# Skip-term matmul moved to the head of each scan accumulation; last batch's gating and output projection started earlier and split in two

A Trainium2 kernel in raw Bass, reviewed for correctness before it was run.

## The reference

~~~python
import numpy as np
import jax
import jax.numpy as jnp
def _softmax(x, axis=-1):
    return jax.nn.softmax(x, axis=axis)
def _gelu(x):
    return jax.nn.gelu(x, approximate=True)
def _silu(x):
    return jax.nn.silu(x)
def _sigmoid(x):
    return jax.nn.sigmoid(x)
def _layernorm(x, axis=-1, eps=1e-05):
    m = jnp.mean(x, axis=axis, keepdims=True)
    v = jnp.var(x, axis=axis, keepdims=True)
    return (x - m) / jnp.sqrt(v + eps)
def _scatter_add(tgt, idx, src, axis=0):
    return tgt.at[idx].add(src)
def _segment_sum(src, seg, n):
    return jax.ops.segment_sum(src, seg, n)
kernel_name = 'mk_adaln_attn_ffn_d1_seqx_r4_ac83b5'
def setup_inputs(seed: int=0):
    np.random.seed(seed)
    _w = jnp.asarray
    def _rec_inputs():
        import jax
        import jax.numpy as jnp
        _rk = jax.random.key(seed)
        x = -0.0002071 + 1 * jax.random.normal(jax.random.fold_in(_rk, 1), (2, 1024, 256), jnp.float32)
        _lenS = 1024 - jax.random.randint(jax.random.fold_in(_rk, 7), (2,), 0, max(1, 1024 // 4) + 1, jnp.int32)
        _lenS2 = 1024 - jax.random.randint(jax.random.fold_in(_rk, 8), (2,), 0, max(1, 1024 // 4) + 1, jnp.int32)
        cond_8 = jax.random.uniform(jax.random.fold_in(_rk, 11), (2, 8), jnp.float32, 0.0, 0.983423)
        return (x, cond_8)
    x, cond_8 = _rec_inputs()
    def _L0_cond_setup():
        import jax, jax.numpy as jnp
        import numpy as np
        R = 16
        ALPHA = 32.0
        SCALING = ALPHA / R
        key = jax.random.key(seed)
        ks = jax.random.split(key, 6)
        B, T, C, O, E = (16, 375, 256, 256, 8)
        x = jax.random.normal(ks[0], (B, T, C), dtype=jnp.float32)
        w = jax.random.uniform(ks[1], (B, E), dtype=jnp.float32)
        W_base = jax.random.normal(ks[2], (O, C), dtype=jnp.float32) * 0.02
        b_base = jax.random.normal(ks[3], (O,), dtype=jnp.float32) * 0.02
        As = jax.random.normal(ks[4], (E, R, C), dtype=jnp.float32) * 0.02
        Bs = jax.random.normal(ks[5], (E, O, R), dtype=jnp.float32) * 0.02
        return {'x': x, 'w': w, 'W_base': W_base, 'b_base': b_base, 'As': As, 'Bs': Bs}
    _L0_cond_all = _L0_cond_setup()
    _L0_cond_in = {k: v for k, v in _L0_cond_all.items() if k in ('W_base', 'b_base', 'As', 'Bs')}
    del _L0_cond_all
    def _L0_attn_setup():
        import jax, jax.numpy as jnp
        import numpy as np
        D_MODEL = 256
        D_INNER = 2 * D_MODEL
        D_STATE = 16
        D_CONV = 4
        DT_RANK = (D_MODEL + 15) // 16
        B, L = (1, 512)
        def _causal_depthwise_conv(x, w, b):
            xp = jnp.pad(x, ((0, 0), (D_CONV - 1, 0), (0, 0)))
            y = b[None, None, :]
            for k in range(D_CONV):
                y = y + xp[:, k:k + x.shape[1], :] * w[None, None, :, k]
            return y
        def _selective_scan(x, dt, Bm, Cm, A, D):
            dA = jnp.exp(dt[..., None] * A)
            dBx = (dt * x)[..., None] * Bm[:, :, None, :]
            def step(h, inputs):
                dA_t, dBx_t, C_t = inputs
                h = dA_t * h + dBx_t
                y = jnp.einsum('bdn,bn->bd', h, C_t)
                return (h, y)
            h0 = jnp.zeros((x.shape[0], x.shape[2], A.shape[1]), x.dtype)
            xs = (jnp.swapaxes(dA, 0, 1), jnp.swapaxes(dBx, 0, 1), jnp.swapaxes(Cm, 0, 1))
            _, ys = jax.lax.scan(step, h0, xs)
            return jnp.swapaxes(ys, 0, 1) + x * D[None, None, :]
        def _mamba_dir(h, in_proj_w, conv_w, conv_b, x_proj_w, dt_proj_w, dt_proj_b, A_log, D, out_proj_w):
            xz = h @ in_proj_w.T
            x, z = (xz[..., :D_INNER], xz[..., D_INNER:])
            x = jax.nn.silu(_causal_depthwise_conv(x, conv_w, conv_b))
            x_dbl = x @ x_proj_w.T
            dt = jax.nn.softplus(x_dbl[..., :DT_RANK] @ dt_proj_w.T + dt_proj_b)
            Bm = x_dbl[..., DT_RANK:DT_RANK + D_STATE]
            Cm = x_dbl[..., DT_RANK + D_STATE:]
            A = -jnp.exp(A_log)
            y = _selective_scan(x, dt, Bm, Cm, A, D)
            y = y * jax.nn.silu(z)
            return y @ out_proj_w.T
        key = jax.random.key(seed)
        ks = jax.random.split(key, 16)
        s = 0.02
        inp = {}
        inp['hidden_states'] = jax.random.normal(ks[0], (B, L, D_MODEL), jnp.float32)
        inp['in_proj_w'] = jax.random.normal(ks[1], (2 * D_INNER, D_MODEL), jnp.float32) * s
        inp['out_proj_w'] = jax.random.normal(ks[2], (D_MODEL, D_INNER), jnp.float32) * s
        for tag, off in (('f', 3), ('r', 9)):
            inp[f'conv_w_{tag}'] = jax.random.normal(ks[off + 0], (D_INNER, D_CONV), jnp.float32) * 0.3
            inp[f'conv_b_{tag}'] = jax.random.normal(ks[off + 1], (D_INNER,), jnp.float32) * 0.02
            inp[f'x_proj_w_{tag}'] = jax.random.normal(ks[off + 2], (DT_RANK + 2 * D_STATE, D_INNER), jnp.float32) * s
            inp[f'dt_proj_w_{tag}'] = jax.random.normal(ks[off + 3], (D_INNER, DT_RANK), jnp.float32) * DT_RANK ** (-0.5)
            inp[f'dt_proj_b_{tag}'] = jnp.log(jnp.expm1(jnp.full((D_INNER,), 0.01, jnp.float32)))
            inp[f'A_log_{tag}'] = jnp.log(jnp.broadcast_to(jnp.arange(1, D_STATE + 1, dtype=jnp.float32), (D_INNER, D_STATE)))
            inp[f'D_{tag}'] = jnp.ones((D_INNER,), jnp.float32)
        return inp
    _L0_attn_all = _L0_attn_setup()
    _L0_attn_in = {k: v for k, v in _L0_attn_all.items() if k in ('in_proj_w', 'out_proj_w', 'conv_w_f', 'conv_b_f', 'x_proj_w_f', 'dt_proj_w_f', 'dt_proj_b_f', 'A_log_f', 'D_f', 'conv_w_r', 'conv_b_r', 'x_proj_w_r', 'dt_proj_w_r', 'dt_proj_b_r', 'A_log_r', 'D_r')}
    del _L0_attn_all
    def _L0_cond2_setup():
        import jax, jax.numpy as jnp
        import numpy as np
        key = jax.random.key(seed)
        k1, k2, k3, k4, k5 = jax.random.split(key, 5)
        B, N, T, O, G = (32, 64, 256, 256, 8)
        x = jax.random.normal(k1, (B, N, T), dtype=jnp.float32)
        y = jax.random.uniform(k2, (B, G), dtype=jnp.float32)
        weight = jax.random.normal(k3, (G, O, T), dtype=jnp.float32) * (1.0 / np.sqrt(T))
        mask = jax.random.uniform(k4, (O, T), dtype=jnp.float32)
        bias = jax.random.normal(k5, (O,), dtype=jnp.float32)
        return {'x': x, 'y': y, 'weight': weight, 'mask': mask, 'bias': bias}
    _L0_cond2_all = _L0_cond2_setup()
    _L0_cond2_in = {k: v for k, v in _L0_cond2_all.items() if k in ('weight', 'mask', 'bias')}
    del _L0_cond2_all
    def _L0_ffn_setup():
        import jax, jax.numpy as jnp
        import numpy as np
        B, T, D = (1, 256, 256)
        E, S, H = (8, 2, 1024)
        key = jax.random.key(seed)
        kx, kg, k1, k2, k3 = jax.random.split(key, 5)
        X = jax.random.normal(kx, (B, T, D), jnp.float32)
        Wg = jax.random.normal(kg, (D, E), jnp.float32) * 0.02
        bg = jnp.zeros((E,), jnp.float32)
        W1 = jax.random.normal(k1, (E, D, H), jnp.float32) * 0.02
        W3 = jax.random.normal(k3, (E, D, H), jnp.float32) * 0.02
        W2 = jax.random.normal(k2, (E, H, D), jnp.float32) * 0.02
        return {'X': X, 'Wg': Wg, 'bg': bg, 'W1': W1, 'W2': W2, 'W3': W3}
    _L0_ffn_all = _L0_ffn_setup()
    _L0_ffn_in = {k: v for k, v in _L0_ffn_all.items() if k in ('Wg', 'bg', 'W1', 'W2', 'W3')}
    del _L0_ffn_all
    return {'x': x, 'cond_8': cond_8, 'L0_cond_W_base': _L0_cond_in['W_base'], 'L0_cond_b_base': _L0_cond_in['b_base'], 'L0_cond_As': _L0_cond_in['As'], 'L0_cond_Bs': _L0_cond_in['Bs'], 'L0_attn_in_proj_w': _L0_attn_in['in_proj_w'], 'L0_attn_out_proj_w': _L0_attn_in['out_proj_w'], 'L0_attn_conv_w_f': _L0_attn_in['conv_w_f'], 'L0_attn_conv_b_f': _L0_attn_in['conv_b_f'], 'L0_attn_x_proj_w_f': _L0_attn_in['x_proj_w_f'], 'L0_attn_dt_proj_w_f': _L0_attn_in['dt_proj_w_f'], 'L0_attn_dt_proj_b_f': _L0_attn_in['dt_proj_b_f'], 'L0_attn_A_log_f': _L0_attn_in['A_log_f'], 'L0_attn_D_f': _L0_attn_in['D_f'], 'L0_attn_conv_w_r': _L0_attn_in['conv_w_r'], 'L0_attn_conv_b_r': _L0_attn_in['conv_b_r'], 'L0_attn_x_proj_w_r': _L0_attn_in['x_proj_w_r'], 'L0_attn_dt_proj_w_r': _L0_attn_in['dt_proj_w_r'], 'L0_attn_dt_proj_b_r': _L0_attn_in['dt_proj_b_r'], 'L0_attn_A_log_r': _L0_attn_in['A_log_r'], 'L0_attn_D_r': _L0_attn_in['D_r'], 'L0_cond2_weight': _L0_cond2_in['weight'], 'L0_cond2_mask': _L0_cond2_in['mask'], 'L0_cond2_bias': _L0_cond2_in['bias'], 'L0_ffn_Wg': _L0_ffn_in['Wg'], 'L0_ffn_bg': _L0_ffn_in['bg'], 'L0_ffn_W1': _L0_ffn_in['W1'], 'L0_ffn_W2': _L0_ffn_in['W2'], 'L0_ffn_W3': _L0_ffn_in['W3']}
def reference(x, cond_8, L0_cond_W_base, L0_cond_b_base, L0_cond_As, L0_cond_Bs, L0_attn_in_proj_w, L0_attn_out_proj_w, L0_attn_conv_w_f, L0_attn_conv_b_f, L0_attn_x_proj_w_f, L0_attn_dt_proj_w_f, L0_attn_dt_proj_b_f, L0_attn_A_log_f, L0_attn_D_f, L0_attn_conv_w_r, L0_attn_conv_b_r, L0_attn_x_proj_w_r, L0_attn_dt_proj_w_r, L0_attn_dt_proj_b_r, L0_attn_A_log_r, L0_attn_D_r, L0_cond2_weight, L0_cond2_mask, L0_cond2_bias, L0_ffn_Wg, L0_ffn_bg, L0_ffn_W1, L0_ffn_W2, L0_ffn_W3):
    import jax
    import jax.numpy as jnp
    def _L0_cond_ref(x, w, W_base, b_base, As, Bs):
        import jax, jax.numpy as jnp
        import numpy as np
        R = 16
        ALPHA = 32.0
        SCALING = ALPHA / R
        out = jnp.einsum('btc,oc->bto', x, W_base) + b_base
        h = jnp.einsum('btc,erc->bter', x, As)
        lora = jnp.einsum('bter,eor,be->bto', h, Bs, w)
        return out + lora * SCALING
    def _L0_attn_ref(hidden_states, in_proj_w, out_proj_w, conv_w_f, conv_b_f, x_proj_w_f, dt_proj_w_f, dt_proj_b_f, A_log_f, D_f, conv_w_r, conv_b_r, x_proj_w_r, dt_proj_w_r, dt_proj_b_r, A_log_r, D_r):
        import jax, jax.numpy as jnp
        import numpy as np
        D_MODEL = 256
        D_INNER = 2 * D_MODEL
        D_STATE = 16
        D_CONV = 4
        DT_RANK = (D_MODEL + 15) // 16
        B, L = (1, 512)
        def _causal_depthwise_conv(x, w, b):
            xp = jnp.pad(x, ((0, 0), (D_CONV - 1, 0), (0, 0)))
            y = b[None, None, :]
            for k in range(D_CONV):
                y = y + xp[:, k:k + x.shape[1], :] * w[None, None, :, k]
            return y
        def _selective_scan(x, dt, Bm, Cm, A, D):
            dA = jnp.exp(dt[..., None] * A)
            dBx = (dt * x)[..., None] * Bm[:, :, None, :]
            def step(h, inputs):
                dA_t, dBx_t, C_t = inputs
                h = dA_t * h + dBx_t
                y = jnp.einsum('bdn,bn->bd', h, C_t)
                return (h, y)
            h0 = jnp.zeros((x.shape[0], x.shape[2], A.shape[1]), x.dtype)
            xs = (jnp.swapaxes(dA, 0, 1), jnp.swapaxes(dBx, 0, 1), jnp.swapaxes(Cm, 0, 1))
            _, ys = jax.lax.scan(step, h0, xs)
            return jnp.swapaxes(ys, 0, 1) + x * D[None, None, :]
        def _mamba_dir(h, in_proj_w, conv_w, conv_b, x_proj_w, dt_proj_w, dt_proj_b, A_log, D, out_proj_w):
            xz = h @ in_proj_w.T
            x, z = (xz[..., :D_INNER], xz[..., D_INNER:])
            x = jax.nn.silu(_causal_depthwise_conv(x, conv_w, conv_b))
            x_dbl = x @ x_proj_w.T
            dt = jax.nn.softplus(x_dbl[..., :DT_RANK] @ dt_proj_w.T + dt_proj_b)
            Bm = x_dbl[..., DT_RANK:DT_RANK + D_STATE]
            Cm = x_dbl[..., DT_RANK + D_STATE:]
            A = -jnp.exp(A_log)
            y = _selective_scan(x, dt, Bm, Cm, A, D)
            y = y * jax.nn.silu(z)
            return y @ out_proj_w.T
        out_fwd = _mamba_dir(hidden_states, in_proj_w, conv_w_f, conv_b_f, x_proj_w_f, dt_proj_w_f, dt_proj_b_f, A_log_f, D_f, out_proj_w)
        h_rev = jnp.flip(hidden_states, axis=1)
        out_rev = _mamba_dir(h_rev, in_proj_w, conv_w_r, conv_b_r, x_proj_w_r, dt_proj_w_r, dt_proj_b_r, A_log_r, D_r, out_proj_w)
        return out_fwd + jnp.flip(out_rev, axis=1)
    def _L0_cond2_ref(x, y, weight, mask, bias):
        import jax, jax.numpy as jnp
        import numpy as np
        masked_w = weight * mask[None, :, :]
        w_bot = jnp.einsum('bg,got->bot', y, masked_w)
        return jnp.einsum('bnt,bot->bno', x, w_bot) + bias
    def _L0_ffn_ref(X, Wg, bg, W1, W2, W3):
        import jax, jax.numpy as jnp
        import numpy as np
        B, T, D = (1, 256, 256)
        E, S, H = (8, 2, 1024)
        logits = jnp.einsum('btd,de->bte', X, Wg) + bg
        topv, topi = jax.lax.top_k(logits, S)
        w = jax.nn.softmax(topv, axis=-1)
        xs = X[:, :, None, :] * w[..., None]
        out = X
        for e in range(E):
            h = jax.nn.silu(jnp.einsum('btsd,dh->btsh', xs, W1[e])) * jnp.einsum('btsd,dh->btsh', xs, W3[e])
            y = jnp.einsum('btsh,hd->btsd', h, W2[e])
            mask = (topi == e)[..., None]
            out = out + jnp.where(mask, y, 0.0).sum(axis=2)
        return out
    x = x + _L0_attn_ref(_L0_cond_ref(x, cond_8, L0_cond_W_base, L0_cond_b_base, L0_cond_As, L0_cond_Bs), L0_attn_in_proj_w, L0_attn_out_proj_w, L0_attn_conv_w_f, L0_attn_conv_b_f, L0_attn_x_proj_w_f, L0_attn_dt_proj_w_f, L0_attn_dt_proj_b_f, L0_attn_A_log_f, L0_attn_D_f, L0_attn_conv_w_r, L0_attn_conv_b_r, L0_attn_x_proj_w_r, L0_attn_dt_proj_w_r, L0_attn_dt_proj_b_r, L0_attn_A_log_r, L0_attn_D_r)
    x = x + _L0_ffn_ref(_L0_cond2_ref(x, cond_8, L0_cond2_weight, L0_cond2_mask, L0_cond2_bias), L0_ffn_Wg, L0_ffn_bg, L0_ffn_W1, L0_ffn_W2, L0_ffn_W3)
    return x
_drawn_inputs = setup_inputs
def setup_inputs(seed=0):
    import zlib
    import numpy as np
    out = dict(_drawn_inputs(seed))
    spreads = {'L0_attn_dt_proj_b_f': (-4.600166320800781, 0.2),
     'L0_attn_D_f': (1.0, 0.2),
     'L0_attn_dt_proj_b_r': (-4.600166320800781, 0.2),
     'L0_attn_D_r': (1.0, 0.2),
     'L0_ffn_bg': (0.0, 0.1)}
    factors = {}
    for name, (base, spread) in spreads.items():
        noise = np.random.default_rng([zlib.crc32(name.encode()), seed]).standard_normal(out[name].shape)
        drawn = base * np.exp(spread * noise) if base else spread * noise
        out[name] = jnp.asarray(drawn.astype(out[name].dtype))
    for name, factor in factors.items():
        out[name] = (out[name] * factor).astype(out[name].dtype)
    return out
~~~

## The kernel before

This version passed the check below.

Parts that the change does not touch are left out, as marked.

~~~python
from contextlib import ExitStack
import numpy as np
import concourse.bass as bass
from concourse import mybir
F = mybir.dt.float32
I32 = mybir.dt.int32
U32 = mybir.dt.uint32
ALU = mybir.AluOpType
ACT = mybir.ActivationFunctionType
AX = mybir.AxisListType
NB, T, C = 2, 1024, 256
DI, NS, RK, KC = 512, 16, 16, 4
XD = RK + 2 * NS
E, H = 8, 1024
NTT = NB * T // 128
NT = (2 * NB * T + E * 127) // 128
PAD = KC - 1
LAG = 3
MOST = 2
class Sig:
    def __init__(self, sem, step):
        self.sem, self.step, self.n = sem, step, 0
class Queue:
    def __init__(self):
        self.items, self.seen = [], {}
    def do(self, fn, *waits, sig=None):
        need = []
        for w in waits:
            if w is None:
                continue
            s, v = w
            if self.seen.get(id(s), 0) < v:
                self.seen[id(s)] = v
                need.append((s.sem, v))
        self.items.append((need, fn, sig))
        if sig is None:
            return None
        sig.n += sig.step
        return (sig, sig.n)
    def emit(self, eng):
        for need, fn, sig in self.items:
            for s, v in need:
                eng.wait_ge(s, v)
            ins = fn(eng) if fn is not None else None
            if sig is not None:
                ins.then_inc(sig.sem, sig.step)
def build(nc, d, out):
    ctx = ExitStack()
    with ctx:
        def sb(name, shape, dt=F):
            return ctx.enter_context(nc.sbuf_tensor(name, shape, dt))
        class Arena:
# ... lines 53 to 63 left out
        def S(name, dma=False):
            if name not in sigs:
                sigs[name] = Sig(ctx.enter_context(nc.semaphore("s_" + name)), 16 if dma else 1)
            return sigs[name]
        def D(name):
            return S(name, True)
        PE, DV, AC, GP, SP = Queue(), Queue(), Queue(), Queue(), Queue()
        Y = [ctx.enter_context(nc.psum_tensor(f"ps_y{j}", [128, T], F)) for j in range(2)]
        PA = ctx.enter_context(nc.psum_tensor("ps_da", [128, T], F))
        P2 = [ctx.enter_context(nc.psum_tensor(f"ps{i}", [128, 512], F)) for i in range(2)]
        PS = [t[:, h * 512:h * 512 + 512] for t in Y + [PA] for h in range(2)] + P2
        X_dram = nc.dram_tensor("X_scratch", (NB * T, C), F, kind="Internal").ap()
        bc_dram = nc.dram_tensor("bc_scratch", (NB * 2, 2 * NS, T), F, kind="Internal").ap()
        NR, NH = 3, 5
        arena = sb("arena", [128, 43 * T + 8 * PAD])
        am = Arena(arena)
        X = [am.view(2, T) for _ in range(NB)]
        xp = am.view(4, T + 2 * PAD)
        xc = [am.view(4, T) for _ in range(2)]
        dt, du, ya = am.view(4, T), am.view(4, T), am.view(4, T)
        sc1 = am.view(2, T)
        ring = am.view(NR, 2, T)
        dA1, hh = am.view(T), am.view(NH, T)
        xd = am.view(T)
        xd, rows = xd[0:XD, :], xd[64:65, 0:128 + C + E]
        first = Arena(ring.rearrange("p a b t -> p (a b t)"))
        asm, bst, bss, wbT = first.view(C), first.view(C), first.view(NB, C), first.view(2, C)
        ident = sb("ident", [128, 128])
        wrep = sb("wrep", [128, NB])
        wmT = sb("wmT", [128, NB, 2, C])
# ... lines 94 to 100 left out
        dtb = sb("dtb", [128, 2, 4])
        Al = sb("Al", [128, 2, 4, NS])
        An = sb("An", [128, 2, 4, NS])
        Dd = sb("Dd", [128, 2, 4])
        wg = sb("wg", [128, 2, E])
        condb = sb("condb", [128, NB, E])
        wbot = sb("wbot", [128, NB, 2, C])
        stg = sb("stg", [128, 2, 2, C])
        diag = sb("diag", [128, 4, 128])
        mx = sb("mx", [128, NTT, E])
        mi = sb("mi", [128, NTT, E], U32)
        early = [(wrep, "wrep"), (bst, "BsT"), (asm, "As2"), (wbT, "WbT")]
        early_x = [(bb, "bb"), (X[0], "xT0")]
        loads = [(cw, "cw"), (cb, "cb"), (xpT, "xpT"), (dtT, "dtT"), (dtb, "dtb"), (Al, "Al"), (Dd, "Dd"),
                 (ident, "ident"), (condb, "condb"), (wg, "wg"), (rows, "rows"), (opT, "opT")]
        def whole(t):
            return t[tuple(slice(None) for _ in t.shape)]
        t_w0 = t_w = t_x0 = None
        for dst, k in early:
            t_w0 = SP.do(lambda e, dst=dst, k=k: e.dma_start(whole(dst), d[k]), sig=D("w0"))
# ... lines 121 to 123 left out
        for dst, k in loads:
            t_w = SP.do(lambda e, dst=dst, k=k: e.dma_start(whole(dst), d[k]), sig=D("w"))
        t_dump = GP.do(lambda e: e.memset(xp[:, 0, PAD:PAD + C], 0.0), sig=S("dz"))
        t_dump = SP.do(lambda e: e.dma_start(out[NB * T:, :], xp[:, 0, PAD:PAD + C]), t_dump, sig=D("dump"))
        t_bss = None
        for b in range(NB):
            t_bss = DV.do(lambda e, b=b: e.tensor_scalar(bss[:, b, :], bst[:, :], wrep[:, b:b + 1], 2.0,
                                                         ALU.mult, ALU.mult), t_w0, sig=S("bss"))
        t_A1 = AC.do(lambda e: e.activation(An[:, :, :, :], Al[:, :, :, :], ACT.Exp), t_w, sig=S("A"))
        t_wm = None
        for b in range(NB):
            t_p = None
            for k in range(2):
                t_p = PE.do(lambda e, b=b, k=k: e.matmul(PS[b][:, k * C:(k + 1) * C], asm[:, k * 128:k * 128 + 128],
                                                         bss[:, b, :], start=True, stop=True), t_w0, t_bss, sig=S("pwm"))
            t_wm = DV.do(lambda e, b=b: e.tensor_tensor(wmT[:, b, :, :], PS[b][:, :].rearrange("p (k o) -> p k o", k=2),
                                                        wbT[:, :, :], ALU.add), t_p, sig=S("wm"))
        t_A = DV.do(lambda e: e.tensor_scalar(An[:, :, :, :], An[:, :, :, :], -1.0, None, ALU.mult), t_A1, sig=S("An"))
        GP.do(lambda e: e.memset(xp[:, :, 0:PAD], 0.0))
        t_pad = GP.do(lambda e: e.memset(xp[:, :, PAD + T:], 0.0), sig=S("pad"))
        t_cw = SP.do(lambda e: e.dma_start(ya.rearrange("p a (g f) -> p (a g) f", g=2), d["w2c"]), sig=D("w2c"))
        t_cw = SP.do(lambda e: e.dma_start(X[1][:, 0, 0:512], d["maskT"]), sig=D("w2c"))
        held, tasks, clock = set(), [], [0]
        units = {"i": 0, "diag": 0}
        diag_free = [None] * 4
        usable = [0, 1, 2, 3, 6, 7]
        def spawn(gen):
            tasks.append([clock[0], gen])
        def step(most):
            clock[0] += 1
            for task in list(tasks):
                if most and task[0] <= clock[0]:
                    try:
                        k = next(task[1])
                        if k:
                            most -= 1
                        task[0] = clock[0] + max(k, 1)
                    except StopIteration:
                        tasks.remove(task)
        def drain():
            while tasks:
                step(99)
        def lock(*names):
            while any(x in held for x in names):
                yield 0
            held.update(names)
        def free(*names):
            held.difference_update(names)
        def bank(box):
            while True:
                for p in usable:
                    if ("bank", p) not in held:
                        held.add(("bank", p))
                        box.append(p)
                        return
                yield 0
        def known(table, *keys):
            while any(k not in table for k in keys):
                yield 0
        last = {}
        pfree = [t_wm] * 8
        HB = [slice(0, 512), slice(512, 1024)]
        t_x1, t_xp, t_cv, t_xc, t_xd, t_bc, t_dt, t_du, t_wb, t_yg, t_ev, t_gt = ({} for _ in range(12))
        t_x2, t_oo, t_yD = {}, {}, {}
        def scaled_ident(col, *waits):
            k = units["diag"] % 4
            units["diag"] += 1
            t = AC.do(lambda e: e.activation(diag[:, k, :], ident[:, :], ACT.Copy, scale=col), t_w, *waits,
                      diag_free[k], sig=S("diag"))
            return k, t
        def second_weights():
            for b in range(NB):
                got = []
                yield from bank(got)
                p = got[0]
                for g in range(E):
                    src = ya[:, g // 2, (g % 2) * 512:(g % 2) * 512 + 512]
                    k, t = scaled_ident(condb[:, b, g:g + 1])
                    yield 1
                    t = diag_free[k] = PE.do(lambda e, g=g, k=k, p=p, src=src: e.matmul(
                        PS[p][:, :], diag[:, k, :], src, start=(g == 0), stop=(g == E - 1)), t, t_cw, pfree[p],
                        sig=S("pwb"))
                last["ya"] = t
                yield 2
                t_wb[b] = pfree[p] = DV.do(lambda e, b=b, p=p: e.tensor_tensor(
                    wbot[:, b, :, :].rearrange("p k o -> p (k o)"), X[1][:, 0, 0:512], PS[p][:, :], ALU.mult), t, t_cw,
                    sig=S("wb"))
                free(("bank", p))
                yield 1
        def conditioned(b):
            t_x = t_x0
            if b:
                yield from known(t_wb, NB - 1)
                t_x = SP.do(lambda e: e.dma_start(X[b], d["xT1"]), t_wb[NB - 1], sig=D("x"))
                yield 3
            for h in HB:
                got = []
                for m in range(2):
                    yield from bank(got)
                t = {}
                for m, p in enumerate(got):
                    for k in range(2):
                        t[m] = PE.do(lambda e, m=m, k=k, p=p, h=h: e.matmul(
                            PS[p][:, :], wmT[:, b, k, m * 128:m * 128 + 128], X[b][:, k, h],
                            start=(k == 0), stop=(k == 1)), t_wm, t_x, pfree[p], sig=S("px1"))
                yield 2
                for m, p in enumerate(got):
                    t_x1[b] = pfree[p] = AC.do(lambda e, m=m, p=p, h=h: e.activation(
                        X[b][:, m, h], PS[p][:, :], ACT.Identity, bias=bb[:, m:m + 1]), t[1], sig=S("x1"))
                    free(("bank", p))
                yield 1
            yield 1
            for m in range(4):
                for h in range(2):
                    spawn(in_proj(b, m, h))
                yield 0 if b else 3
        def in_proj(b, m, h):
            if b:
                yield from known(t_cv, (2 * b - 1, m))
            got = []
            yield from bank(got)
            p = got[0]
            for k in range(2):
                t = PE.do(lambda e, k=k: e.matmul(
                    PS[p][:, :], ipT[:, k, m * 128:m * 128 + 128], X[b][:, k, HB[h]],
                    start=(k == 0), stop=(k == 1)), t_x1[b], t_ip, pfree[p], sig=S("pin"))
            yield 2
            t_xp[b, m, h] = pfree[p] = AC.do(lambda e: e.activation(
                xp[:, m, PAD + h * 512:PAD + h * 512 + 512], PS[p][:, :], ACT.Copy), t, last.get("xpr"), t_pad, t_dump,
                sig=S("xp"))
            free(("bank", p))
        def conv(q, m):
            b, r = q // 2, q % 2
            yield from known(t_xp, (b, m, 0), (b, m, 1))
            if q >= 2:
                yield from known(t_ev, (q - 2, m))
            acc = xc[q % 2][:, m, :]
            def tap(k):
                if r == 0:
# ... lines 263 to 265 left out
            t = AC.do(lambda e: e.activation(acc, tap(0), ACT.Identity, bias=cb[:, r, m:m + 1],
                                             scale=cw[:, r, m, 0:1]), t_xp[b, m, 0], t_xp[b, m, 1], t_w,
                      t_ev.get((q - 2, m)), sig=S("cv0"))
            yield 2
            for k in range(1, KC):
                t = DV.do(lambda e, k=k: e.scalar_tensor_tensor(
                    acc, tap(k), cw[:, r, m, k:k + 1], acc, ALU.mult, ALU.add), t, sig=S("cv"))
                if k < KC - 1:
                    yield 1
            last["xpr"] = t_cv[q, m] = t
        def activated(q):
            r = q % 2
            def rows_of(h, k, p):
                return PE.do(lambda e: e.matmul(
                    PS[p][0:XD, :], xpT[:, r, k, :], xc[q % 2][:, k, HB[h]], start=(k == 0), stop=(k == 3)),
                    t_xc[q, k], t_w, pfree[p], sig=S("pxd"))
            def rows_out(h, p, t):
                pfree[p] = t = AC.do(lambda e: e.activation(xd[:, HB[h]], PS[p][0:XD, :], ACT.Copy),
# ... lines 284 to 287 left out
            if not q:
                yield from bank(got)
                yield from bank(got)
            for m in range(4):
                yield from known(t_cv, *[(q, j) for j in (range(4) if q else (m,))])
                if m == 0:
                    yield 2
                t_xc[q, m] = AC.do(lambda e, m=m: e.activation(xc[q % 2][:, m, :], xc[q % 2][:, m, :], ACT.Silu),
                                   t_cv[q, m], sig=S("xc"))
                if q == 0 and m < 3:
                    for h, p in enumerate(got):
                        rows_of(h, m, p)
                if q and m % 2:
                    yield 2
            if q:
                for h in range(2):
                    got = []
                    yield from bank(got)
                    for k in range(4):
                        t = rows_of(h, k, got[0])
                        yield 1
                    yield 1
                    t = rows_out(h, got[0], t)
            else:
                t = [rows_of(h, 3, p) for h, p in enumerate(got)]
                yield 1
                t = [rows_out(h, p, t[h]) for h, p in enumerate(got)][1]
            t_xd[q] = t
            yield 5
            last["xdr2"] = t_bc[q] = SP.do(lambda e: e.dma_start(bc_dram[q], xd[RK:XD, :]), t, sig=D("bcw"))
        def steps(q, m):
            r = q % 2
            s = sc1[:, m % 2, :]
            yield from known(t_xd, q)
            yield 2
            yield from lock(("sc", m % 2))
            got = []
            yield from bank(got)
            yield from bank(got)
            t = {}
            for h, p in enumerate(got):
                t[h] = last["xdr"] = PE.do(lambda e, h=h, p=p: e.matmul(
                    PS[p][:, :], dtT[:, r, m * 128:m * 128 + 128], xd[0:RK, HB[h]], start=True, stop=True),
                    t_xd[q], pfree[p], sig=S("pdt"))
                yield 1
            yield 1
            for h, p in enumerate(got):
                t_v = pfree[p] = AC.do(lambda e, h=h, p=p: e.activation(
                    dt[:, m, HB[h]], PS[p][:, :], ACT.Identity, bias=dtb[:, r, m:m + 1]),
                    t[h], last.get(("dtr", m)), sig=S("dtv"))
                free(("bank", p))
            yield 1
            t = AC.do(lambda e: e.activation(s, dt[:, m, :], ACT.Abs), t_v, last.get(("sc", m % 2)), sig=S("sp1"))
            yield 1
            t = AC.do(lambda e: e.activation(s, s, ACT.Exp, scale=-1.0), t, sig=S("sp2"))
            yield 1
            t = AC.do(lambda e: e.activation(s, s, ACT.Ln, bias=1.0), t, sig=S("sp3"))
            yield 2
            t = last[("sc", m % 2)] = t_dt[q, m] = DV.do(lambda e: e.scalar_tensor_tensor(
                dt[:, m, :], dt[:, m, :], 0.0, s, ALU.max, ALU.add), t, sig=S("dt"))
            free(("sc", m % 2))
            yield 1
            t_du[q, m] = GP.do(lambda e: e.tensor_tensor(du[:, m, :], dt[:, m, :], xc[q % 2][:, m, :], ALU.mult),
                               t, t_xc[q, m], last.get(("dur", m)), sig=S("du"))
        def prepare(q):
            for m in range(4):
                spawn(conv(q, m))
            spawn(activated(q))
        ring_free, ring_i = [t_wm] * NR, 0
        scan_t, hc_t, pe_t, scans, adds = [], [], [], [], []
        def scan_unit(q, n, j, m, slot, t_r):
            r = q % 2
            i = units["i"]
            units["i"] += 1
            def ago(lst, k):
                return lst[i - k] if i >= k else None
            da = dA1 if i % 2 else PA[:, :]
            last[("dtr", m)] = t_a = AC.do(lambda e: e.activation(
                da, dt[:, m, :], ACT.Exp, scale=An[:, r, m, n:n + 1]), t_dt[q, m], t_A, ago(scan_t, 2), pfree[4],
                sig=S("dA"))
            last[("dur", m)] = t_u = DV.do(lambda e: e.tensor_tensor(
                hh[:, i % NH, :], du[:, m, :], ring[:, slot, 0, :], ALU.mult), t_du[q, m], t_r, ago(pe_t, NH), sig=S("u"))
            def scan():
                t_s = DV.do(lambda e: e.tensor_tensor_scan(
                    hh[:, i % NH, :], da, hh[:, i % NH, :], 0.0, ALU.mult, ALU.add), t_a, t_u,
                    sig=S("scan"))
                scan_t.append(t_s)
                ring_free[slot] = t_h = GP.do(lambda e: e.tensor_tensor(
                    hh[:, i % NH, :], hh[:, i % NH, :], ring[:, slot, 1, :], ALU.mult), t_s, t_r, sig=S("hc"))
                hc_t.append(t_h)
            if n == NS - 1:
                kd, t_d = scaled_ident(Dd[:, r, m:m + 1])
            def add():
                for h in range(2):
                    t = PE.do(lambda e, h=h: e.matmul(
                        Y[j][:, HB[h]], ident[:, :], hh[:, i % NH, HB[h]], start=(n == 0), stop=False),
                        hc_t[i], pfree[2 * j + h], t_w, sig=S("py"))
                pe_t.append(t)
                if n == NS - 1:
                    for h in range(2):
                        t = PE.do(lambda e, h=h: e.matmul(
                            Y[j][:, HB[h]], diag[:, kd, :], xc[q % 2][:, m, HB[h]], start=False, stop=True),
                            t_d, t_xc[q, m], sig=S("pD"))
                    t_yD[q, m] = diag_free[kd] = t
                    if j == 1:
                        evac(q, m // 2)
            scans.append(scan)
            adds.append(add)
        def follow(ns, na):
            while len(scans) > ns:
                scans.pop(0)()
            while len(adds) > na:
                adds.pop(0)()
        def ring_load(q, n):
            nonlocal ring_i
            slot = ring_i % NR
            ring_i += 1
            for w in range(2):
                t = SP.do(lambda e, w=w: e.dma_start(
                    ring[:, slot, w, :], bc_dram[q, w * NS + n:w * NS + n + 1, :].to_broadcast([128, T])),
                    t_bc[q], ring_free[slot], sig=D(f"ring{slot}"))
            return slot, t
        def evac(q, pr):
            for j in range(2):
                m = 2 * pr + j
                if q % 2 == 0:
                    t = AC.do(lambda e, j=j, m=m: e.activation(ya[:, m, :], Y[j][:, :], ACT.Copy), t_yD[q, m],
                              last.get("ya"), sig=S("ev"))
                else:
                    t = t_yg[q // 2, m] = DV.do(lambda e, j=j, m=m: e.tensor_tensor(
                        ya[:, m, :], ya[:, m, :], Y[j][:, ::-1], ALU.add), t_yD[q, m], t_ev[q - 1, m], sig=S("fl"))
                t_ev[q, m] = pfree[2 * j] = pfree[2 * j + 1] = t
        ones_r, bias2, bgr = rows[:, 0:128], rows[:, 128:128 + C], rows[:, 128 + C:128 + C + E]
        def gate(b, m):
            if b < NB - 1:
                yield from known(t_yg, (b, m))
                yield from lock(("sc", m % 2))
                z, after = sc1[:, m % 2, :], [last[("sc", m % 2)]]
            else:
                yield from known(t_cv, *[(NQ - 1, j) for j in range(4)])
                z, after = xp[:, m, 0:T], [t_cv[NQ - 1, j] for j in range(4)]
            got = []
            yield from bank(got)
            yield from bank(got)
            t = {}
            for h, p in enumerate(got):
                for k in range(2):
                    t[h] = last[("x1r", m)] = PE.do(lambda e, h=h, k=k, p=p: e.matmul(
                        PS[p][:, :], ipT[:, k, DI + m * 128:DI + m * 128 + 128], X[b][:, k, HB[h]],
                        start=(k == 0), stop=(k == 1)), t_x1[b], pfree[p], sig=S("pz"))
                    yield 1
            yield 1
            for h, p in enumerate(got):
                t[h] = pfree[p] = AC.do(lambda e, h=h, p=p: e.activation(
                    z[:, HB[h]], PS[p][:, :], ACT.Silu), t[h], *after, sig=S("z"))
                free(("bank", p))
            yield 3
            yield from known(t_yg, (b, m))
            t_gt[b, m] = t_z = DV.do(lambda e: e.tensor_tensor(
                ya[:, m, :], ya[:, m, :], z, ALU.mult), t[1], t_yg[b, m], sig=S("yg"))
            if b < NB - 1:
                last[("sc", m % 2)] = t_z
                free(("sc", m % 2))
        def out_proj(b):
            yield from known(t_gt, *[(b, m) for m in range(4)])
            yield 6
            t_x = SP.do(lambda e: e.dma_start(X[b], d[f"xT{b}"]), *[last[("x1r", m)] for m in range(4)], sig=D("x"))
            yield 2
            for m in range(2):
                for h in range(2):
                    spawn(out_block(b, m, h, t_x))
        def out_block(b, m, h, t_x):
            got = []
            yield from bank(got)
            p = got[0]
            for k in range(4):
                t = PE.do(lambda e, k=k: e.matmul(
                    PS[p][:, :], opT[:, k, m * 128:m * 128 + 128], ya[:, k, HB[h]],
                    start=(k == 0), stop=(k == 3)), t_gt[b, k], t_w, pfree[p], sig=S("po"))
                yield 1
            last["ya"] = t_oo[b, m, h] = t
            yield 1
            t_x2[b, m, h] = pfree[p] = DV.do(lambda e: e.tensor_tensor(
                X[b][:, m, HB[h]], PS[p][:, :], X[b][:, m, HB[h]], ALU.add), t, t_x, sig=S("x2"))
            free(("bank", p))
        def tile(b, i):
            tt = b * (T // 128) + i
            if b < NB - 1:
                st = i % 2
                sX, sB, after = stg[:, st, 0, :], stg[:, st, 1, :], []
                sT = sB
            else:
                st = 2 + i
                sX, sB = (dt[:, i // 2, (i % 2) * 512 + w * C:(i % 2) * 512 + w * C + C] for w in range(2))
                sT = du[:, i // 4, (i % 4) * C:(i % 4) * C + C]
                after = [last[k, m] for k in ("dtr", "dur") for m in range(4)]
            h = i // 4
            cols = slice(i * 128, i * 128 + 128)
            yield from known(t_x2, (b, 0, h), (b, 1, h))
            yield 1
            yield from lock(("stg", st))
            got = []
            yield from bank(got)
            p = got[0]
            for k in range(2):
                PE.do(lambda e, k=k: e.matmul(
                    PS[p][:, 0:C], X[b][:, k, cols], wbot[:, b, k, :], start=(k == 0), stop=False),
                    t_x2[b, 0, h], t_x2[b, 1, h], t_wb[b], pfree[p])
            PE.do(lambda e: e.matmul(PS[p][:, 0:C], ones_r, bias2, start=False, stop=True), t_w)
            for k in range(2):
                t_t = PE.do(lambda e, k=k: e.transpose(
                    PS[p][:, C + k * 128:C + k * 128 + 128], X[b][:, k, cols], ident[:, :]), sig=S("px2"))
            yield 2
            t_X = AC.do(lambda e: e.activation(sX, PS[p][:, 0:C], ACT.Copy), t_t, last.get(("stg", st)), *after,
                        sig=S("X"))
            yield 1
            t_b = pfree[p] = DV.do(lambda e: e.tensor_tensor(
                sB, PS[p][:, C:2 * C], sX, ALU.add), t_X, last.get(("lg", st)), sig=S("base"))
            free(("bank", p))
            yield 6
            rows_ = slice(tt * 128, tt * 128 + 128)
            SP.do(lambda e: e.dma_start(X_dram[rows_, :], sX), t_X, sig=D(f"st{st}"))
            last[("stg", st)] = SP.do(lambda e: e.dma_start(out[rows_, :], sB), t_b, sig=D(f"st{st}"))
            yield 1
            got = []
            yield from bank(got)
            p3 = got[0]
            for k in range(2):
                t = PE.do(lambda e, k=k: e.transpose(
                    PS[p3][:, k * 128:k * 128 + 128], sX[:, k * 128:k * 128 + 128], ident[:, :]),
                    t_X, pfree[p3], sig=S("pXT"))
            yield 2
            t = AC.do(lambda e: e.activation(sT, PS[p3][:, 0:C], ACT.Copy), t,
                      last[("stg", st)] if b < NB - 1 else None, sig=S("XT"))
            yield 2
            for k in range(2):
                PE.do(lambda e, k=k: e.matmul(
                    PS[p3][:, 0:E], sT[:, k * 128:k * 128 + 128], wg[:, k, :], start=(k == 0), stop=False), t)
            t = last[("lg", st)] = PE.do(lambda e: e.matmul(PS[p3][:, 0:E], ones_r, bgr, start=False, stop=True),
                                         sig=S("plg"))
            yield 2
            t = DV.do(lambda e: e.max(mx[:, tt, :], PS[p3][:, 0:E]), t, sig=S("mx"))
            yield 1
            last["mi"] = pfree[p3] = DV.do(lambda e: e.max_index(mi[:, tt, :], mx[:, tt, :], PS[p3][:, 0:E]), t,
                                           sig=S("mi"))
            free(("bank", p3), ("stg", st))
        def post(b):
            for m in range(4):
                spawn(gate(b, m))
            spawn(out_proj(b))
        def tiles(b):
            for i in range(T // 128):
                spawn(tile(b, i))
        NQ, NA = 2 * NB, 2 * NTT
        rv = Arena(wmT[:, :, :, :].rearrange("p b k o -> p (b k o)"))
        iot, triu, ones, lane, tile_no, ids, dump = (
            rv.view(NTT, E), rv.view(128), rv.view(128), rv.view(128), rv.view(NT), rv.view(NA), rv.view(1))
        spawn(conditioned(0))
        prepare(0)
        for m in range(2):
            spawn(steps(0, m))
        drain()
        usable[:] = [6, 7]
        for q in range(NQ):
            for pr in range(2):
                if pr == 0:
                    for m in (2, 3):
                        spawn(steps(q, m))
                    if q == 0:
                        spawn(second_weights())
                    if q + 1 < NQ:
                        prepare(q + 1)
                    if q % 2 == 0 and q + 2 < NQ:
                        spawn(conditioned(q // 2 + 1))
                else:
                    if q + 1 < NQ:
                        for m in range(2):
                            spawn(steps(q + 1, m))
                    if q % 2:
                        post(q // 2)
                    if q and q % 2 == 0:
                        tiles(q // 2 - 1)
                    if q == NQ - 1:
                        tiles(NB - 1)
                if (q, pr) == (NQ - 1, 1):
                    t_c = SP.do(lambda e: e.dma_start(rv.tensor[:, 0:rv.at], d["rc"]), t_x1[NB - 1], sig=D("rc"))
                for n in range(NS):
                    slot, t_r = ring_load(q, n)
                    for j in range(2):
                        scan_unit(q, n, j, 2 * pr + j, slot, t_r)
                        follow(1, LAG)
                        step(3 if q == 1 else 2)
                if pr == 0:
                    while (q, 3) not in t_du or NB - 1 not in t_wb:
                        step(2)
                    while q and q % 2 == 0 and len(t_oo) < 4 * (q // 2):
                        step(2)
                else:
                    while q + 1 < NQ and (q + 1, 1) not in t_du:
                        step(2)
        follow(0, 0)
        usable[:] = [0, 1, 2, 3, 4, 5, 6, 7]
        pfree[4] = pfree[5] = scan_t[-2]
        drain()
        af = Arena(arena)
        m_done = [last["mi"], last["ya"]] + [last[k, st] for k in ("stg", "lg") for st in range(2 + T // 128)]
        NW = 3
        w1, w3 = af.view(NW, 2, H), af.view(NW, 2, H)
        w2 = af.view(NW, 8, C)
        xi = af.view(3, C)
        xw = af.view(2, C)
        xsT = af.view(2, 2, 128)
# ... lines 600 to 613 left out
        def warm(n, *waits):
            for _ in range(n):
                PE.do(lambda e: e.matmul(PS[5][:, :], ident[:, :], opT[:, 0:2, :].rearrange("p k o -> p (k o)"),
                                         start=True, stop=True), *waits)
        V = S("rt")
        def dv(fn, *w):
            return DV.do(fn, *w, sig=V)
        t_ed = dv(lambda e: e.tensor_tensor(ed, mx[:, :, 1], mx[:, :, 0], ALU.subtract), *m_done)
        t_ex = AC.do(lambda e: e.activation(ed, ed, ACT.Exp), t_ed, sig=S("ex"))
        t = dv(lambda e: e.tensor_copy(idxf, mi[:, :, 0:2]))
        dv(lambda e: e.tensor_tensor(oh0, iot, idxf[:, :, 0:1].to_broadcast([128, NTT, E]), ALU.is_equal), t, t_c)
        t_oh = dv(lambda e: e.tensor_tensor(oh1, iot, idxf[:, :, 1:2].to_broadcast([128, NTT, E]), ALU.is_equal), t)
        t_mm = dv(lambda e: e.tensor_tensor(mm, oh0, oh1, ALU.add), t_oh)
        mf = mm.rearrange("p a e -> p (a e)")
        t_p = PE.do(lambda e: e.matmul(PS[1][:, 0:128], ones, mf, start=True, stop=True), t_mm, t_c, sig=S("prx"))
        t_p2 = PE.do(lambda e: e.matmul(PS[0][:, 0:128], triu, mf, start=True, stop=True), sig=S("prx"))
        t = dv(lambda e: e.tensor_scalar(dn, ed, 1.0, None, ALU.add), t_ex)
        t = dv(lambda e: e.reciprocal(wt[:, 0, :], dn), t)
        t_wt = dv(lambda e: e.tensor_tensor(wt[:, 1, :], ed, wt[:, 0, :], ALU.mult), t)
        t_tot = dv(lambda e: e.tensor_copy(tot.rearrange("p a e -> p (a e)"), PS[1][:, 0:128]), t_p)
        for e_ in range(E):
            t_cs = dv(lambda e, e_=e_: e.tensor_tensor_scan(cs[:, :, e_], ones[:, 0:NTT], tot[:, :, e_], 0.0, ALU.mult,
                                                           ALU.add), t_tot)
        t = dv(lambda e: e.tensor_scalar(cf, cs[:, NTT - 1, :], 127.0, None, ALU.add), t_cs)
        t = dv(lambda e: e.tensor_copy(tli[:, :], cf), t)
        t = dv(lambda e: e.tensor_scalar(tli[:, :], tli[:, :], 7, None, ALU.arith_shift_right), t)
        t = dv(lambda e: e.tensor_copy(tl, tli[:, :]), t)
        t = dv(lambda e: e.tensor_tensor_scan(tend, ones[:, 0:E], tl, 0.0, ALU.mult, ALU.add), t)
        t_ts = dv(lambda e: e.tensor_tensor(tst, tend, tl, ALU.subtract), t)
        t = dv(lambda e: e.tensor_tensor(cmpt, tile_no.rearrange("p (o e) -> p o e", e=1).to_broadcast([128, NT, E]),
                                         tst.rearrange("p (o e) -> p o e", o=1).to_broadcast([128, NT, E]),
                                         ALU.is_ge), t_ts)
        t = dv(lambda e: e.tensor_reduce(eif, cmpt, AX.X, ALU.add), t)
        t_eid = dv(lambda e: e.tensor_scalar(eid[:, :], eif, -1.0, None, ALU.add), t)
        warm(6, t_eid)
        t = dv(lambda e: e.tensor_scalar(bse, tst, 128.0, None, ALU.mult), t_ts)
        t1 = dv(lambda e: e.tensor_tensor(pa, cs, tot, ALU.subtract), t_cs)
        t1 = dv(lambda e: e.tensor_tensor(pa, pa, PS[0][:, 0:128].rearrange("p (a e) -> p a e", e=E), ALU.add), t1, t_p2)
        t1 = dv(lambda e: e.tensor_tensor(pa, pa, bse.rearrange("p (o e) -> p o e", o=1).to_broadcast([128, NTT, E]),
                                          ALU.add), t, t1)
        for s_, oh in ((0, oh0), (1, oh1)):
            t = dv(lambda e, oh=oh: e.tensor_tensor(pt, oh, pa, ALU.mult), t1)
            t1 = dv(lambda e, s_=s_: e.tensor_reduce(posf[:, s_, :], pt, AX.X, ALU.add), t)
        t = dv(lambda e: e.tensor_copy(posi[:, :], posf.rearrange("p s a -> p (s a)")), t1)
        dv(lambda e: e.tensor_scalar(loi[:, :], posi[:, :], 127, None, ALU.bitwise_and), t)
# ... lines 659 to 787 left out
def layout(i):
# ... lines 789 to 820 left out
    ids = np.tile(np.arange(NB * T, dtype=np.float32).reshape(NTT, 128).T + 1, (1, 2))
# ... lines 822 to 828 left out
def kernel(**inputs):
# ... lines 830 to 834 left out
    d = {k: nc.dram_tensor("in_" + k, a.shape, mybir.dt.from_np(a.dtype), kind="ExternalInput").ap()
         for k, a in arrays.items()}
    out = nc.dram_tensor("out_x", (NB * T + 128, C), F, kind="ExternalOutput").ap()
# ... lines 838 to 842 left out
~~~

## The change

The skip term `D*x` now opens the PSUM accumulation of each channel block, so the block's last scan matmul closes it and evacuation can follow at once. For the last batch, the gate matmuls and their SiLU are spawned half a pass earlier, and the residual reload waits only for the gate matmuls. The output projection of that batch is split into channel blocks (0, 1) and (2, 3). Its first half then runs beside the remaining scans and shortens the tail.

~~~diff
--- before.py
+++ after.py
@@ -15,9 +15,8 @@
 NTT = NB * T // 128
 NT = (2 * NB * T + E * 127) // 128
 PAD = KC - 1
 LAG = 3
-MOST = 2
 class Sig:
     def __init__(self, sem, step):
         self.sem, self.step, self.n = sem, step, 0
 class Queue:
@@ -183,9 +182,9 @@
         last = {}
         pfree = [t_wm] * 8
         HB = [slice(0, 512), slice(512, 1024)]
         t_x1, t_xp, t_cv, t_xc, t_xd, t_bc, t_dt, t_du, t_wb, t_yg, t_ev, t_gt = ({} for _ in range(12))
-        t_x2, t_oo, t_yD = {}, {}, {}
+        t_x2, t_xs, t_oo, t_yD, t_z = {}, {}, {}, {}, {}
         def scaled_ident(col, *waits):
             k = units["diag"] % 4
             units["diag"] += 1
             t = AC.do(lambda e: e.activation(diag[:, k, :], ident[:, :], ACT.Copy, scale=col), t_w, *waits,
@@ -374,22 +373,24 @@
                 scan_t.append(t_s)
                 ring_free[slot] = t_h = GP.do(lambda e: e.tensor_tensor(
                     hh[:, i % NH, :], hh[:, i % NH, :], ring[:, slot, 1, :], ALU.mult), t_s, t_r, sig=S("hc"))
                 hc_t.append(t_h)
-            if n == NS - 1:
+            if n == 0:
                 kd, t_d = scaled_ident(Dd[:, r, m:m + 1])
             def add():
+                if n == 0:
+                    for h in range(2):
+                        t = PE.do(lambda e, h=h: e.matmul(
+                            Y[j][:, HB[h]], diag[:, kd, :], xc[q % 2][:, m, HB[h]], start=True, stop=False),
+                            t_d, t_xc[q, m], pfree[2 * j + h], sig=S("pD"))
+                    diag_free[kd] = t
                 for h in range(2):
                     t = PE.do(lambda e, h=h: e.matmul(
-                        Y[j][:, HB[h]], ident[:, :], hh[:, i % NH, HB[h]], start=(n == 0), stop=False),
-                        hc_t[i], pfree[2 * j + h], t_w, sig=S("py"))
+                        Y[j][:, HB[h]], ident[:, :], hh[:, i % NH, HB[h]], start=False, stop=(n == NS - 1)),
+                        hc_t[i], t_w, sig=S("py"))
                 pe_t.append(t)
                 if n == NS - 1:
-                    for h in range(2):
-                        t = PE.do(lambda e, h=h: e.matmul(
-                            Y[j][:, HB[h]], diag[:, kd, :], xc[q % 2][:, m, HB[h]], start=False, stop=True),
-                            t_d, t_xc[q, m], sig=S("pD"))
-                    t_yD[q, m] = diag_free[kd] = t
+                    t_yD[q, m] = t
                     if j == 1:
                         evac(q, m // 2)
             scans.append(scan)
             adds.append(add)
@@ -440,36 +441,43 @@
             for h, p in enumerate(got):
                 t[h] = pfree[p] = AC.do(lambda e, h=h, p=p: e.activation(
                     z[:, HB[h]], PS[p][:, :], ACT.Silu), t[h], *after, sig=S("z"))
                 free(("bank", p))
+            t_z[b, m] = t[1]
             yield 3
             yield from known(t_yg, (b, m))
-            t_gt[b, m] = t_z = DV.do(lambda e: e.tensor_tensor(
+            t_gt[b, m] = t_g = DV.do(lambda e: e.tensor_tensor(
                 ya[:, m, :], ya[:, m, :], z, ALU.mult), t[1], t_yg[b, m], sig=S("yg"))
             if b < NB - 1:
-                last[("sc", m % 2)] = t_z
+                last[("sc", m % 2)] = t_g
                 free(("sc", m % 2))
         def out_proj(b):
-            yield from known(t_gt, *[(b, m) for m in range(4)])
+            yield from known(t_z, *[(b, m) for m in range(4)])
             yield 6
             t_x = SP.do(lambda e: e.dma_start(X[b], d[f"xT{b}"]), *[last[("x1r", m)] for m in range(4)], sig=D("x"))
-            yield 2
-            for m in range(2):
+            for ks in ((0, 1, 2, 3),) if b < NB - 1 else ((0, 1), (2, 3)):
+                yield from known(t_gt, *[(b, k) for k in ks])
+                yield 2
                 for h in range(2):
-                    spawn(out_block(b, m, h, t_x))
-        def out_block(b, m, h, t_x):
+                    for m in range(2):
+                        spawn(out_block(b, m, h, ks, t_x))
+        def out_block(b, m, h, ks, t_x):
+            if ks[0]:
+                yield from known(t_xs, (b, m, h))
             got = []
             yield from bank(got)
             p = got[0]
-            for k in range(4):
+            for k in ks:
                 t = PE.do(lambda e, k=k: e.matmul(
                     PS[p][:, :], opT[:, k, m * 128:m * 128 + 128], ya[:, k, HB[h]],
-                    start=(k == 0), stop=(k == 3)), t_gt[b, k], t_w, pfree[p], sig=S("po"))
+                    start=(k == ks[0]), stop=(k == ks[-1])), t_gt[b, k], t_w, pfree[p], sig=S("po"))
                 yield 1
-            last["ya"] = t_oo[b, m, h] = t
-            yield 1
-            t_x2[b, m, h] = pfree[p] = DV.do(lambda e: e.tensor_tensor(
-                X[b][:, m, HB[h]], PS[p][:, :], X[b][:, m, HB[h]], ALU.add), t, t_x, sig=S("x2"))
+            if ks[-1] == 3:
+                last["ya"] = t_oo[b, m, h] = t
+            yield 1
+            t = pfree[p] = DV.do(lambda e: e.tensor_tensor(
+                X[b][:, m, HB[h]], PS[p][:, :], X[b][:, m, HB[h]], ALU.add), t, t_xs.get((b, m, h), t_x), sig=S("x2"))
+            (t_x2 if ks[-1] == 3 else t_xs)[b, m, h] = t
             free(("bank", p))
         def tile(b, i):
             tt = b * (T // 128) + i
             if b < NB - 1:
@@ -552,8 +560,10 @@
             for pr in range(2):
                 if pr == 0:
                     for m in (2, 3):
                         spawn(steps(q, m))
+                    if q + 1 == NQ:
+                        post(NB - 1)
                     if q == 0:
                         spawn(second_weights())
                     if q + 1 < NQ:
                         prepare(q + 1)
@@ -562,9 +572,9 @@
                 else:
                     if q + 1 < NQ:
                         for m in range(2):
                             spawn(steps(q + 1, m))
-                    if q % 2:
+                    if q % 2 and q + 1 < NQ:
                         post(q // 2)
                     if q and q % 2 == 0:
                         tiles(q // 2 - 1)
                     if q == NQ - 1:
~~~

## The check

The check is the build for the chip, then a run in the instruction-level simulator with its race detector on. The run must end, and the outputs must be finite and agree with the reference within bounds. The ways it can end:

A. it passes
B. a data race: two accesses to the same memory (SBUF, PSUM or DRAM) that nothing orders, a PSUM bank conflict among them
C. a semaphore race: a wait that different increments can meet, or an increment or clear that is not ordered with a wait and can change what the wait sees
D. deadlock or hang: instructions wait on each other for ever, whether the build finds the cycle, the simulator stops, or the run times out
E. NaN or inf turns up in an output or on the way
F. wrong values: finite, but they differ from the reference by more than the check allows
G. a read of memory that was never written or still holds another tile's data, or an access out of bounds
H. the build refuses the kernel: no space, an operand or instruction that the hardware rules do not allow, or a check of the builder such as low-precision accumulation
I. the chip stops the program with an error

## The review, before the run

**Y accumulation.** At `n == 0`, `pD` runs with `start=True` on each half of `Y[j]`, and each half is one 512-column bank. Every `py` then uses `start=False`, with `stop` at `n == NS - 1`. Both are on PE in program order and cover the same columns, so the written bits are right. The `pfree[2 * j + h]` wait moved to `pD`. `adds` is FIFO, so the previous `evac` has already set it. `t_yD` is now the last `py`, and `pD` precedes it on PE. The old code relied on the same in-order completion in the other direction. `conv(q+2)` overwrites `xc` only after `t_ev`, which follows `t_yD`.

**Diag slots (four).** This is the first doubtful place. `diag_free[kd]` is set only when the lagged `add` runs, and `second_weights` draws from the same slots in pass 0.
- Unit 0 takes slot 0. Its `step(2)` is used up by two `steps` tasks.
- Unit 1 takes slot 1, then `second_weights` takes 2.
- After unit 2 it takes 3.
- Unit 3 pops add 0 before its step, so reuse of slot 0 sees the ticket.
- Unit 4 pops add 1 before slot 1 is reused.

This is safe, with no slack. Later half-passes take two slots each.

**Host-side bank allocation.** This deserves the least trust. During the passes `usable` is [6, 7]. `steps` and `gate` each take two banks one at a time, so two half-holders would spin the build for ever. `post(NB - 1)` now runs beside `steps(3, 2)` and `steps(3, 3)`, with tiles of batch 0 still unfinished. A half-holder is polled before every later task. The danger is therefore a gate taking one bank while `steps(3, 2)`, earlier in the list, still sits in its `yield 2`.

Counting pass 2, second half, from step 0:
- Tiles 0 and 1 end at steps 26 and 29.
- Tile 2 frees its first bank at 29 and sleeps until 35.
- Tile 3 takes bank 6 at 29 and frees it at 32, the first step of pass 3, then sleeps until 38.
- `steps(3, 2)` first yields at 32.
- At 33 `steps(3, 3)` yields and gate 0 finds both banks free.

From 34 on `steps(3, 2)`, and from 35 on `steps(3, 3)`, are polled before every gate. They get both banks at 50 and 53. Gate 1 gets both at 69, as the wait loop ends. The remaining gates have only single-bank tasks beside them. The margin is one step, but the schedule is deterministic.

**Deadlock in queues.** Every wait names a ticket already emitted, so the engine queues cannot form a cycle.

**X[1] reload.** `out_proj` waits for all four `t_z`, so the `x1r` tickets are final. The DMA waits on them, and earlier `in_proj` reads precede them on PE. Semaphore `x` reaches 16, 32 and 48. PE work that depends on the second DMA precedes the gate reads that release the third.

**Split projection.** The first half adds into X after `t_x`. The second half requires `known(t_xs, ...)` and waits on `t_xs`. `t_x2`, `t_oo` and `last["ya"]` are set only when `ks[-1] == 3`. The two halves use `start`/`stop` from `ks[0]` and `ks[-1]` and update `pfree[p]`. Only `ya` blocks already gated are read.

**z in xp.** The AC write waits on every `t_cv[3, j]`. Nothing writes `xp` after that.

**dt/du reused as staging.** `after` may be sampled early, but the tiles need `t_x2`. That still depends on channels 2 and 3 and so on every scan.

**Pass 2 evacuation over ya.** The loop on `len(t_oo) < 4` still holds before `evac(2, 0)`. Batch 0 fills `t_oo` once per block.

**Names and numerics.** The local `t_z` in `gate` became `t_g`, so the dictionary is not shadowed. No shown line uses `MOST`. Only the fp32 summation order changes.

Chances: A 0.86, B 0.04, C 0.01, D 0.04, E 0.005, F 0.02, G 0.01, H 0.01, I 0.005.

Forecast: A

## The result

The version passed the check.

## Which parts matter

Each of these was run through the same check:

- the change without its part at lines 19 to 19 (from `MOST = 2`) of the kernel before: passed the check
- the change without its part at lines 378 to 391 (from `if n == NS - 1:`) of the kernel before: passed the check

## Why

The version passed, so the build ended, and the simulator with its race detector found no fault. The orderings below are read from the code. Only two parts were tested by leaving them out.

**Skip term first in Y.** At `n == 0` the `pD` matmul has `start=True, stop=False` and waits on `pfree[2 * j + h]`. Every `py` then has `start=False`. Both run on PE in program order over the same columns. The Trainium skill's PSUM page says that a first-flagged matmul clears the written bits of its whole bank and overwrites, and that later matmuls add where the bit is set.

- Leaving `start=(n == 0)` on `py` would have made the first scan term overwrite `D*x`.
- Leaving the `pfree` wait on `py` alone would have let `pD` overwrite Y while `evac` still read it.

The wait always finds its ticket. `adds` is popped in order, and the `add` that calls `evac` comes before the next half-pass's first `add`.

**Diagonal slots.** Units 0 and 1 draw slots 0 and 1. `second_weights` first runs in the step after unit 1, taking slot 2, then slot 3 after unit 2, then slot 0 after unit 3. By then `adds` holds four entries, so `follow(1, LAG)` has popped add 0 and set `diag_free[0]`. Slot 1 goes the same way after unit 4. With `step` placed before `follow`, ScalarE would refill slot 0 with no wait on the `pD` that reads it.

**Reload of X[1].** The key `("x1r", m)` is shared by both batches. `out_proj` samples it only after `known(t_z, ...)` for all four blocks of this batch. A sample taken earlier could have picked batch 0's tickets, and the DMA could then overwrite X[1] under the gate matmuls.

**Split projection.** The first half adds into X after `t_x`, and the second after `t_xs`. `(t_x2 if ks[-1] == 3 else t_xs)` keeps the tiles back until both sums are in.

That line also protects `dt` and `du`, which batch 1's tiles reuse as staging. `after` may be sampled before the last scans are traced. However, the ticket in `t_x2` depends on `t_gt`, `fl`, `t_yD` and so on every scan. Setting `t_x2` after the first half would have given half-summed tiles and unordered staging writes.

**z of the last batch.** It lies in `xp`, ordered by `t_cv`, and needs no lock. Had a gate spawned this early taken the `("sc", ...)` lock before its wait for `t_yg`, it could have kept the lock until `t_yg`, while `steps(3, ...)` waited for it. The loop `while (q, 3) not in t_du` would then spin in the build.

**Banks 6 and 7.** `steps` and `gate` each collect two banks one at a time. Two half-holders formed while a `steps` task still needed banks would stall the build, and the finished build shows that this did not happen. Two gates that half-held later would be released once `usable` is widened to all eight banks before `drain()`.

**What the runs decide.** Without the part at `MOST = 2` the kernel still passed, and no printed line reads `MOST`. With the skip term put back at the end it also passed. The early gates and the split projection therefore do not need the new skip order.

Not run: each slip above, the early `post(NB - 1)` alone, and the split alone. The evidence does not settle how much room the bank schedule has.

## On a chip

The pass covers ordering and values in the simulator, but whether the tail gets shorter on a chip is shown by nothing here. The accumulation order agrees with the written-bit behaviour that the skill's PSUM page reports as measured on trn2, and that page adds that a mistake there gives wrong numbers with no error. No chip run of this kernel is shown.

## The review in hindsight

The forecast was right. The deciding steps were tying each moved wait to its new place: `pfree` to `pD`, `t_z` to the reload, and `t_xs` and `t_x2` to the two projection halves. The review also saw that early sampling of `after` does no harm because the tiles need `t_x2`. The diagonal slot count holds when repeated from the code.

The weaker part is the bank timeline ("The margin is one step"). Its step numbers come from hand counting through many tasks, and no run confirms or denies them. The pass shows only that the build loop ended. The review did mark that place as deserving the least trust.

## What to carry to other kernels

When a term moves from the end of an accumulation group to its head, move the start flag, the stop flag and the wait that guards the bank together: the skill's PSUM page says a second first-flagged matmul clears the first one's bits with no error, and a wait left behind lets the new first matmul overwrite the bank while it is still read. When a buffer slot's release ticket is recorded by lagged code, count draws against releases at the tightest point. When a sum is split in two, check that readers are released only by the last part. A pass does not show how much slack a schedule has.
